# A change to a kernel

A Trainium2 kernel in Tile for eight cores. Each change is traced through the code before it is run; then its result is given, and at the end why.

## The inputs

From the reference program:

~~~python
kernel_name = 'mk_seq_preln_d1_jaxref_r8_c0f5d7'
_drawn_inputs = setup_float32
def setup_float32(seed: int=0):
    np.random.seed(seed)
    _w = jnp.asarray
    def _L0_attn_setup():
        import jax, jax.numpy as jnp
        import numpy as np
        EPS = 1e-08
        def log_g(x):
            return jnp.where(x >= 0, jnp.log(jax.nn.relu(x) + 0.5 + EPS), -jax.nn.softplus(-x) + EPS)
        key = jax.random.key(0)
        k_x, k_w = jax.random.split(key)
        B, S, D, H = (8, 512, 128, 128)
        x_t = jax.random.normal(k_x, (B, S, D), dtype=jnp.float32)
        std = np.sqrt(2.0 / (5.0 * (3 * H)))
        W = jax.random.normal(k_w, (3 * H, D), dtype=jnp.float32) * std
        return {'x_t': x_t, 'W': W}
    _L0_attn_in = _L0_attn_setup()
    def _L0_ffn_setup():
        import jax, jax.numpy as jnp
        import numpy as np
        B, S, D, E, F = (2, 256, 128, 8, 512)
        key = jax.random.key(0)
        k1, k2, k3, k4 = jax.random.split(key, 4)
        x = jax.random.normal(k1, (B, S, D), dtype=jnp.float32)
        gate_w = jax.random.normal(k2, (E, D), dtype=jnp.float32) * 0.02
        w1 = jax.random.normal(k3, (E, D, F), dtype=jnp.float32) * 0.02
        w2 = jax.random.normal(k4, (E, F, D), dtype=jnp.float32) * 0.02
        return {'x': x, 'gate_w': gate_w, 'w1': w1, 'w2': w2}
    _L0_ffn_in = _L0_ffn_setup()
    _d = {'L0_attn_x_t': _L0_attn_in['x_t'], 'L0_attn_W': _L0_attn_in['W'], 'L0_ffn_gate_w': _L0_ffn_in['gate_w'], 'L0_ffn_w1': _L0_ffn_in['w1'], 'L0_ffn_w2': _L0_ffn_in['w2']}
    _x0 = _d['L0_attn_x_t']
    _d['L0_attn_x_t'] = jax.random.normal(jax.random.fold_in(jax.random.key(0), 1), (16, 256, 128), dtype=_x0.dtype)
    del _x0
    return _d
def setup_float32(seed=0):
    import zlib
    import numpy as np
    out = dict(_drawn_inputs(seed))
    spreads = {}
    factors = {}
    for name, (base, spread) in spreads.items():
        noise = np.random.default_rng([zlib.crc32(name.encode()), seed]).standard_normal(out[name].shape)
        drawn = base * np.exp(spread * noise) if base else spread * noise
        out[name] = jnp.asarray(drawn.astype(out[name].dtype))
    for name, factor in factors.items():
        out[name] = (out[name] * factor).astype(out[name].dtype)
    return out
def setup_inputs():
    return {k: jnp.asarray(v).astype(jnp.bfloat16) for k, v in setup_float32(0).items()}
~~~

## The kernel

This version passes the check below.

~~~python
import concourse.bass as bass
from concourse import mybir
from concourse.libnrt import PhysicalAddress
from concourse.replica_groups import get_dma_mask_from_physical, logical_to_physical_core_id
AF = mybir.ActivationFunctionType
OP = mybir.AluOpType
AX = mybir.AxisListType
BF = mybir.dt.bfloat16
F16 = mybir.dt.float16
F32 = mybir.dt.float32
U32 = mybir.dt.uint32
I32 = mybir.dt.int32
ET = mybir.EngineType
B, S, D, E, F = 16, 256, 128, 8, 512
T = 4
C = 64
NS = E * C
NX = D + E + 1
LN_EPS = 1e-05
EPS = 1e-08
def mask_to_root(arm, r):
    base = arm.logical - arm.logical % 8
    node = arm.node_id_4
    return get_dma_mask_from_physical(logical_to_physical_core_id(base + r, node), logical_to_physical_core_id(base, node))
def input_shard_spec():
    return {"L0_attn_x_t": (("core_a", "core_b", "hbm"), None, None)}
def kernel(tc, ins, outs):
    nc = tc.nc
    out = outs[0]
    x_in = ins["L0_attn_x_t"]
    w_in = ins["L0_attn_W"]
    gw_in = ins["L0_ffn_gate_w"]
    w1_in = ins["L0_ffn_w1"]
    w2_in = ins["L0_ffn_w2"]
    with (
        tc.sbuf_pool(name="const", bufs=1) as cp,
        tc.sbuf_pool(name="work", bufs=4) as wp,
        tc.tile_pool(name="psa", bufs=3, space=bass.MemoryType.PSUM) as psa,
        tc.tile_pool(name="psb", bufs=2, space=bass.MemoryType.PSUM) as psb,
        tc.tile_pool(name="psr", bufs=1, space=bass.MemoryType.PSUM) as psr,
        tc.tile_pool(name="psx", bufs=2, space=bass.MemoryType.PSUM) as psx,
    ):
        x = cp.tile([128, 2, 2, D], BF, name="x")
        w = cp.tile([128, 3, D], BF, name="w")
        gw = cp.tile([E, D], BF, name="gw")
        xv = x_in[:, :, :].rearrange("b (p j) d -> b p j d", j=2)
        nc.sync.dma_start(out=x[:, 0], in_=xv[0])
        nc.scalar.dma_start(out=x[:, 1], in_=xv[1])
        nc.sync.dma_start(out=w[:], in_=w_in[:, :].rearrange("(c p) d -> p c d", p=128))
        nc.scalar.dma_start(out=gw[:], in_=gw_in[:, :])
        w1 = cp.tile([128, E, F], BF, name="w1")
        w2 = cp.tile([128, E, 4, D], BF, name="w2")
        for e in range(0, E, 4):
            nc.sync.dma_start(out=w1[:, e : e + 4], in_=w1_in[e : e + 4, :, :].rearrange("e d f -> d e f"))
            nc.sync.dma_start(out=w2[:, e : e + 4], in_=w2_in[e : e + 4, :, :].rearrange("e (p c) d -> p e c d", c=4))
        eps = cp.tile([128, 1], F32, name="eps")
        mhalf = cp.tile([128, 2], F32, name="mhalf")
        onesb = cp.tile([128, 128], BF, name="onesb")
        many = cp.tile([128, 128], BF, name="many")
        ident = cp.tile([128, 128], BF, name="ident")
        identh = cp.tile([128, 128], F16, name="identh")
        aug = cp.tile([128, 2, NX], F32, name="aug")
        tri = cp.tile([128, 128], BF, name="tri")
        iota8 = cp.tile([128, 2, E], F32, name="iota8")
        base = cp.tile([1, 2, E], BF, name="base")
        iotas = cp.tile([128, NS], F16, name="iotas")
        iotap = cp.tile([128, 4], F32, name="iotap")
        every = [cp.tile([128, 8, 2, D], BF, name=f"every{b}") for b in range(2)]
        nc.vector.memset(onesb[:], 1.0)
        nc.vector.memset(eps[:], LN_EPS)
        nc.vector.memset(many[:], 128.0)
        nc.vector.memset(mhalf[:], -0.5)
        for i in range(2):
            nc.vector.memset(aug[:, i, D + E : NX], (-1.0 if i == 0 else 1.0) / D)
        nc.gpsimd.affine_select(out=ident[:], in_=onesb[:], compare_op=OP.is_equal, fill=0.0, base=0,
                                pattern=[[-1, 128]], channel_multiplier=1)
        nc.gpsimd.affine_select(out=tri[:], in_=onesb[:], compare_op=OP.is_gt, fill=0.0, base=0,
                                pattern=[[1, 128]], channel_multiplier=-1)
        nc.gpsimd.iota(iota8[:], pattern=[[0, 2], [1, E]], base=0, channel_multiplier=0, allow_small_or_imprecise_dtypes=True)
        nc.gpsimd.iota(base[:], pattern=[[0, 2], [C, E]], base=0, channel_multiplier=0, allow_small_or_imprecise_dtypes=True)
        nc.gpsimd.iota(iotas[:], pattern=[[1, NS]], base=0, channel_multiplier=0, allow_small_or_imprecise_dtypes=True)
        nc.gpsimd.iota(iotap[:], pattern=[[2 * C, 4]], base=0, channel_multiplier=1, allow_small_or_imprecise_dtypes=True)
        for b in range(2):
            nc.gpsimd.memset(every[b][:].bitcast(F32), 0.0)
        nc.gpsimd.tensor_copy(aug[:, 0, 0:D], ident[:])
        nc.gpsimd.tensor_copy(identh[:], ident[:])
        wT = cp.tile([128, 3, 128], BF, name="wT")
        st = cp.tile([128, 4, 6], F32, name="st")
        mv = cp.tile([128, 4, 2], F32, name="mv")
        sd = cp.tile([128, 4], F32, name="sd")
        rs = cp.tile([128, 4], F32, name="rs")
        xn = cp.tile([128, 4, D], BF, name="xn")
        xnT = [cp.tile([128, S], BF, name=f"xnT{b}") for b in range(2)]
        sp = [cp.tile([128, 2, S], F32, name=f"sp{b}") for b in range(2)]
        dd = [cp.tile([128, S], F32, name=f"d{b}") for b in range(2)]
        gsum = cp.tile([E, 1], F32, name="gsum")
        gm = cp.tile([E, 1], F32, name="gm")
        gwc = cp.tile([E, D], F32, name="gwc")
        xr = cp.tile([128, 4, 128], F32, name="xr")
        fg = [cp.tile([128, S], F32, name=f"fg{b}") for b in range(2)]
        sh = [cp.tile([128, S], F32, name=f"sh{b}") for b in range(2)]
        gg = [cp.tile([128, S], F32, name=f"gg{b}") for b in range(2)]
        v = [cp.tile([128, S], F32, name=f"v{b}") for b in range(2)]
        hT = [cp.tile([128, S], F32, name=f"hT{b}") for b in range(2)]
        res = [cp.tile([128, 2, D], BF, name=f"res{b}") for b in range(2)]
        m8 = [cp.tile([128, 2, 8], F32, name=f"m8{b}") for b in range(2)]
        i8 = [cp.tile([128, 2, 8], U32, name=f"i8{b}") for b in range(2)]
        mask = [cp.tile([128, 2, E], BF, name=f"mask{b}") for b in range(2)]
        tie = [cp.tile([128, 2], BF, name=f"tie{b}") for b in range(2)]
        prod = [cp.tile([128, 2, E], F32, name=f"prod{b}") for b in range(2)]
        slot = [cp.tile([128, 2], F32, name=f"slot{b}") for b in range(2)]
        slot16 = [cp.tile([128, 2], F16, name=f"slot16{b}") for b in range(2)]
        lg = [cp.tile([128, 2, E + 1], F32, name=f"lg{b}") for b in range(2)]
        sq = cp.tile([128, D], BF, name="sq")
        ss = [cp.tile([128, 2], F32, name=f"ss{b}") for b in range(2)]
        vs = [cp.tile([128, 2], F32, name=f"vs{b}") for b in range(2)]
        rs2 = [cp.tile([128, 2], F32, name=f"rs2{b}") for b in range(2)]
        xc = [cp.tile([128, 2, D], BF, name=f"xc{b}") for b in range(2)]
        P = [cp.tile([128, 2, NS], BF, name=f"P{b}") for b in range(2)]
        xs = [[cp.tile([128, NS // n], BF, name=f"xs{b}{i}") for i in range(n)] for b, n in ((0, 2), (1, 1))]
        srow = [cp.tile([128, S], F16, name=f"srow{b}") for b in range(2)]
        PT = [[cp.tile([128, S], BF, name=f"PT{b}{q}") for q in range(4)] for b in range(2)]
        most = cp.tile([1, 1], I32, name="most")
        warm = cp.tile([128, 1], F32, name="warm")
        def stats(b):
            for j in range(2):
                nc.vector.bn_stats(st[:, 2 * b + j], x[:, b, j])
        def spread(b):
            for j in range(2):
                nc.vector.bn_aggr(mv[:, 2 * b + j], st[:, 2 * b + j])
            bs = slice(2 * b, 2 * b + 2)
            nc.scalar.activation(sd[:, bs], mv[:, bs, 1], AF.Sqrt, bias=eps[:])
        def inverse(b):
            bs = slice(2 * b, 2 * b + 2)
            nc.vector.reciprocal(rs[:, bs], sd[:, bs])
        def normed(b, j, eng, pn):
            t = 2 * b + j
            eng.tensor_scalar(xn[:, t], x[:, b, j], mv[:, t, 0:1], rs[:, t : t + 1], op0=OP.subtract, op1=OP.mult)
            nc.tensor.transpose(pn[:, j], xn[:, t], ident[:])
        def gates(b, pn):
            nc.vector.tensor_copy(xnT[b][:].rearrange("d (p j) -> d j p", j=2), pn[:])
            g = psa.tile([128, 2, S], F32, tag="pa", name="gfi")
            for c in range(2):
                nc.tensor.matmul(g[:, c], lhsT=wT[:, c], rhs=xnT[b][:], start=True, stop=True)
            nc.scalar.activation(sp[b][:], g[:], AF.Softplus, scale=-1.0)
        def drive(b, gh):
            nc.vector.scalar_tensor_tensor(gg[b][:], gh[b][:], 0.5 + EPS, sh[b][:], op0=OP.add, op1=OP.max)
        def weigh(b, eng):
            eng.scalar_tensor_tensor(v[b][:], fg[b][:], 1.0, gg[b][:], op0=OP.subtract, op1=OP.mult)
        def scan(b):
            nc.vector.tensor_tensor_scan(hT[b][:], fg[b][:], v[b][:], 0.0, op0=OP.mult, op1=OP.add)
        def add_state(b):
            for j in range(2):
                hj = hT[b][:].rearrange("d (p j) -> d j p", j=2)[:, j]
                nc.tensor.matmul(x1[b][:, j], lhsT=hj, rhs=aug[:, 1], start=False, stop=j == 1)
        def logits(b):
            nc.vector.tensor_copy(lg[b][:], x1[b][:, :, D:NX])
        def peak(b):
            for j in range(2):
                nc.vector.max(m8[b][:, j], lg[b][:, j, 0:E])
        def squares(b, j):
            nc.scalar.activation(sq[:], x1[b][:, j, 0:D], AF.Square, bias=lg[b][:, j, E : E + 1], accum_out=ss[b][:, j : j + 1])
        def rstd(b, js):
            nc.gpsimd.tensor_scalar(vs[b][:, js], ss[b][:, js], 1.0 / D, LN_EPS, op0=OP.mult, op1=OP.add)
            nc.gpsimd.tensor_tensor(rs2[b][:, js], vs[b][:, js], mhalf[:, js], op=OP.pow)
        def onehot(b):
            nc.vector.tensor_tensor(mask[b][:], lg[b][:, :, 0:E], m8[b][:, :, 0:1].to_broadcast([128, 2, E]), op=OP.is_equal)
        def ties(b):
            nc.vector.tensor_tensor(tie[b][:], m8[b][:, :, 0], m8[b][:, :, 1], op=OP.is_equal)
        t = {}
        def first(b):
            pool, tag = ((psr, "pr"), (psb, "pb"))[b]
            rk = t["rk", b] = pool.tile([128, 4, E], F32, tag=tag, name="rk")
            nc.tensor.matmul(rk[:, 0:2], lhsT=onesb[0:1, :], rhs=base[:], start=True, stop=False)
        def rank(b):
            rk = t["rk", b]
            nc.tensor.matmul(rk[:, 0:2], lhsT=tri[:], rhs=mask[b][:], start=False, stop=False)
            nc.tensor.matmul(rk[:, 1], lhsT=onesb[:], rhs=mask[b][:, 0], start=False, stop=b == 0)
            if b == 1:
                for i in range(2):
                    for j in range(2):
                        nc.tensor.matmul(rk[:, 2 + i], lhsT=onesb[:], rhs=mask[i][:, j], start=False, stop=False)
                for i in range(2):
                    nc.tensor.matmul(rk[:, 2 + i, 0:2], lhsT=many[:], rhs=tie[i][:], start=False, stop=i == 1)
        def centre(b):
            for j in range(2):
                nc.scalar.activation(xc[b][:, j], x1[b][:, j, 0:D], AF.Identity, bias=lg[b][:, j, E : E + 1])
        def pick(b):
            nc.vector.tensor_tensor(prod[b][:], mask[b][:], t["rk", b][:, 0:2], op=OP.mult)
        def place(b):
            nc.vector.tensor_reduce(slot[b][:], prod[b][:], axis=AX.X, op=OP.add)
        def place16(b):
            nc.vector.tensor_copy(slot16[b][:], slot[b][:])
        def spread_slots(b):
            psl = t["psl", b] = psr.tile([128, 2, 128], F32, tag="pr", name="psl")
            for j in range(2):
                nc.tensor.matmul(psl[:, j], lhsT=slot16[b][:, j : j + 1].to_broadcast([128, 128]), rhs=identh[:], start=True, stop=True)
        def slotrow(b):
            nc.scalar.copy(srow[b][:], t["psl", b][:].rearrange("p t q -> p (t q)"))
        def sortmat(b, j):
            nc.vector.tensor_scalar(P[b][:, j], iotas[:], slot[b][:, j : j + 1], rs2[b][:, j : j + 1], op0=OP.is_equal, op1=OP.mult)
        def gather(b, j):
            k = len(xs[b])
            n = NS // k
            for i in range(k):
                if j == 0:
                    t["xs", b, i] = psa.tile([128, n], F32, tag="pa", name="pxs")
            for i in range(k):
                nc.tensor.matmul(t["xs", b, i][:], lhsT=xc[b][:, j], rhs=P[b][:, j, i * n : (i + 1) * n], start=j == 0, stop=j == 1)
        def sorted_rows(b, i, eng):
            if eng is nc.scalar:
                eng.copy(xs[b][i][:], t["xs", b, i][:])
            else:
                eng.tensor_copy(xs[b][i][:], t["xs", b, i][:])
        def unsortmat(b, q):
            nc.vector.tensor_scalar(PT[b][q][:], srow[b][:], iotap[:, q : q + 1], None, op0=OP.is_equal)
        def up(b, q):
            h = t["h", b, q] = psa.tile([128, 2, 4, C], F32, tag="pa", name="h")
            for k in range(2):
                e = 2 * q + k
                n = E // len(xs[b])
                for c in range(4):
                    nc.tensor.matmul(h[:, k, c], lhsT=w1[:, e, c::4], rhs=xs[b][e // n][:, (e % n) * C : (e % n + 1) * C],
                                     start=True, stop=True)
        def act(b, q):
            g = t["g", b, q] = wp.tile([128, 2, 4, C], BF, name="g")
            nc.scalar.activation(g[:], t["h", b, q][:], AF.Gelu)
        def down(b, q):
            pool, tag = ((psb, "pb"), (psb, "pb"), (psr, "pr"), (psb, "pb"))[q]
            o = t["o", b, q] = pool.tile([128, D], F32, tag=tag, name="o")
            for c in range(4):
                for k in range(2):
                    nc.tensor.matmul(o[k * C : (k + 1) * C], lhsT=t["g", b, q][:, k, c], rhs=w2[:, 2 * q + k, c], start=c == 0, stop=c == 3)
        def outb(b, q):
            ob = t["ob", b, q] = wp.tile([128, D], BF, name="ob")
            nc.vector.tensor_copy(ob[:], t["o", b, q][:])
        def back(b, q):
            for j in range(2):
                nc.tensor.matmul(x1[b][:, j, 0:D], lhsT=PT[b][q][:, j * 128 : (j + 1) * 128], rhs=t["ob", b, q][:],
                                 start=False, stop=q == 3 and j == 1, skip_group_check=True)
        def result(b, eng):
            if eng is nc.scalar:
                eng.copy(res[b][:], x1[b][:, :, 0:D])
            else:
                eng.tensor_copy(res[b][:], x1[b][:, :, 0:D])
        def largest():
            nc.vector.tensor_reduce(most[:], t["rk", 1][0:1, 2:4].rearrange("p b e -> p (b e)"), axis=AX.X, op=OP.max)
        def every_expert():
            xa = cp.tile([128, 4, D], BF, name="xa")
            xaT = cp.tile([128, 4, 128], BF, name="xaT")
            mf = cp.tile([128, 4, E], F32, name="mf")
            acc = cp.tile([128, 4, D], F32, name="acc")
            for b in range(2):
                for j in range(2):
                    u = 2 * b + j
                    nc.tensor.matmul(x1[b][:, j], lhsT=xr[:, u], rhs=aug[:, 0], start=j == 0, stop=False)
                add_state(b)
                nc.vector.tensor_copy(acc[:, 2 * b : 2 * b + 2], x1[b][:, :, 0:D])
                for j in range(2):
                    nc.vector.max_index(i8[b][:, j], m8[b][:, j], lg[b][:, j, 0:E])
                nc.vector.tensor_tensor(mf[:, 2 * b : 2 * b + 2], iota8[:], i8[b][:, :, 0:1].to_broadcast([128, 2, E]), op=OP.is_equal)
                for j in range(2):
                    u = 2 * b + j
                    nc.vector.tensor_scalar(xa[:, u], xc[b][:, j], rs2[b][:, j : j + 1], None, op0=OP.mult)
                    pa = psb.tile([128, 128], BF, tag="pb", name="pa")
                    nc.tensor.transpose(pa[:], xa[:, u], ident[:])
                    nc.vector.tensor_copy(xaT[:, u], pa[:])
            for e in range(E):
                ga = wp.tile([128, 4, 4, 128], BF, name="ga")
                for c in range(4):
                    ha = psa.tile([128, 4, 128], F32, tag="pa", name="ha")
                    nc.tensor.matmul(ha[:], lhsT=w1[:, e, c::4], rhs=xaT[:], start=True, stop=True)
                    nc.scalar.activation(ga[:, c], ha[:], AF.Gelu)
                for u in range(4):
                    oa = psb.tile([128, D], F32, tag="pb", name="oa")
                    for c in range(4):
                        nc.tensor.matmul(oa[:], lhsT=ga[:, c, u], rhs=w2[:, e, c], start=c == 0, stop=c == 3)
                    nc.vector.scalar_tensor_tensor(acc[:, u], oa[:], mf[:, u, e : e + 1], acc[:, u], op0=OP.mult, op1=OP.add)
            for b in range(2):
                nc.gpsimd.tensor_copy(res[b][:], acc[:, 2 * b : 2 * b + 2])
        def busy(n, pool=psa, tag="pa"):
            pb = pool.tile([128, 512], F32, tag=tag, name="busy")
            for _ in range(n):
                nc.tensor.matmul(pb[:], lhsT=ident[:], rhs=x[:].rearrange("p b j d -> p (b j d)"), start=True, stop=True)
        with tc.manual_schedule(engines={ET.PE, ET.Activation, ET.DVE}):
            pxr = psx.tile([128, 4, 128], BF, tag="px", name="pxr")
            for b in range(2):
                for j in range(2):
                    nc.tensor.transpose(pxr[:, 2 * b + j], x[:, b, j], ident[:])
            pw = psr.tile([128, 3, 128], BF, tag="pr", name="pw")
            for c in range(3):
                nc.tensor.transpose(pw[:, c], w[:, c], ident[:])
            pn = [psb.tile([128, 2, 128], BF, tag="pb", name="pn") for b in range(2)]
            stats(0)
            spread(0)
            stats(1)
            nc.scalar.copy(xr[:], pxr[:])
            inverse(0)
            spread(1)
            nc.scalar.copy(wT[:], pw[:])
            normed(0, 0, nc.vector, pn[0])
            normed(0, 1, nc.vector, pn[0])
            inverse(1)
            normed(1, 0, nc.vector, pn[1])
            normed(1, 1, nc.vector, pn[1])
            gates(0, pn[0])
            gates(1, pn[1])
            nc.vector.tensor_reduce(gsum[:], gw[:], axis=AX.X, op=OP.add)
            nc.vector.tensor_scalar(gm[:], gsum[:], 1.0 / D, None, op0=OP.mult)
            nc.vector.tensor_scalar(gwc[:], gw[:], gm[:], None, op0=OP.subtract)
            gh = [psb.tile([128, S], F32, tag="pb", name="gh") for b in range(2)]
            for b in range(2):
                nc.tensor.matmul(gh[b][:], lhsT=wT[:, 2], rhs=xnT[b][:], start=True, stop=True)
            pg = psr.tile([128, E], F32, tag="pr", name="pg")
            nc.tensor.transpose(pg[:], gwc[:], aug[0:E, 0, 0:E])
            busy(1)
            nc.vector.tensor_copy(aug[:, 0, D : D + E], pg[:])
            nc.vector.tensor_scalar(aug[:, 1, 0 : D + E], aug[:, 0, 0 : D + E], -1.0, None, op0=OP.mult)
            for b in range(2):
                nc.vector.tensor_tensor(dd[b][:], sp[b][:, 0], sp[b][:, 1], op=OP.subtract)
            x1 = []
            for b in range(2):
                xl = psx.tile([128, 2, NX], F32, tag="px", name="x1")
                for j in range(2):
                    nc.tensor.matmul(xl[:, j], lhsT=xr[:, 2 * b + j], rhs=aug[:, 0], start=j == 0, stop=False)
                x1.append(xl)
            for b in range(2):
                nc.scalar.activation(sh[b][:], gh[b][:], AF.Sigmoid)
            for b in range(2):
                nc.scalar.activation(fg[b][:], dd[b][:], AF.Sigmoid, scale=-1.0)
            nc.scalar.activation(warm[:], eps[:], AF.Gelu)
            drive(0, gh)
            drive(1, gh)
            weigh(0, nc.vector)
            weigh(1, nc.vector)
            scan(0)
            scan(1)
            busy(2)
            add_state(0)
            add_state(1)
            plan = [
                (19.90, logits, 0), (20.12, peak, 0), (20.40, onehot, 0), (20.50, logits, 1), (20.60, ties, 0), (20.72, peak, 1),
                (21.00, onehot, 1), (21.10, pick, 0), (21.19, ties, 1), (21.30, place, 0), (21.45, sortmat, 0, 0),
                (21.77, pick, 1), (21.86, place16, 0), (21.91, place, 1), (21.95, sortmat, 0, 1), (22.30, place16, 1), (22.38, largest),
                (22.90, sortmat, 1, 0), (23.23, sortmat, 1, 1),
                (23.70, unsortmat, 0, 0), (23.90, unsortmat, 0, 1), (24.10, unsortmat, 0, 2), (24.30, unsortmat, 0, 3),
                (24.90, sorted_rows, 1, 0, nc.vector), (25.52, unsortmat, 1, 0), (25.72, unsortmat, 1, 1), (25.92, unsortmat, 1, 2),
                (26.12, unsortmat, 1, 3), (26.50, outb, 0, 0), (26.76, outb, 0, 1), (27.02, outb, 0, 2), (27.28, outb, 0, 3),
                (28.20, result, 0, nc.vector), (28.60, outb, 1, 0), (28.86, outb, 1, 1), (29.12, outb, 1, 2), (29.38, outb, 1, 3),
                (20.13, squares, 0, 0), (20.47, squares, 0, 1), (20.82, squares, 1, 0), (21.16, squares, 1, 1), (21.50, centre, 0), (22.00, centre, 1),
                (20.53, rstd, 0, slice(0, 1)), (21.30, rstd, 0, slice(1, 2)), (22.00, rstd, 1, slice(0, 2)),
                (22.83, sorted_rows, 0, 0, nc.scalar), (23.10, sorted_rows, 0, 1, nc.scalar), (23.36, slotrow, 0),
                (23.70, act, 0, 0), (24.18, act, 0, 1), (24.66, act, 0, 2), (25.14, slotrow, 1), (25.40, act, 0, 3), (25.88, act, 1, 0),
                (26.36, act, 1, 1), (26.84, act, 1, 2), (27.32, act, 1, 3), (30.00, result, 1, nc.scalar),
                (20.35, first, 0), (20.36, first, 1), (20.69, rank, 0), (20.90, busy, 1), (21.29, rank, 1), (21.55, busy, 1),
                (22.00, gather, 0, 0), (22.27, busy, 1), (22.50, gather, 0, 1), (22.80, spread_slots, 0), (22.95, busy, 1),
                (23.30, up, 0, 0), (23.56, up, 0, 1), (23.83, up, 0, 2), (24.10, gather, 1, 0), (24.37, gather, 1, 1), (24.65, spread_slots, 1),
                (24.80, up, 0, 3), (25.70, up, 1, 0), (25.95, up, 1, 1), (26.00, down, 0, 0), (26.37, down, 0, 1), (26.63, down, 0, 2), (26.90, down, 0, 3),
                (26.05, up, 1, 2), (27.15, up, 1, 3), (27.45, back, 0, 0), (27.55, back, 0, 1), (27.65, back, 0, 2), (27.75, back, 0, 3),
                (28.10, down, 1, 0), (28.47, down, 1, 1), (28.73, down, 1, 2), (29.00, down, 1, 3),
                (29.30, back, 1, 0), (29.40, back, 1, 1), (29.50, back, 1, 2), (29.60, back, 1, 3),
            ]
            for _, stage, *args in sorted(plan, key=lambda p: p[0]):
                stage(*args)
            n = nc.values_load(most[0:1, 0:1], engines=[ET.PE, ET.Activation, ET.DVE, ET.Pool], min_val=0, max_val=S + S * 128)
        with tc.If(n > C, preferred_fallthrough_block=False):
            every_expert()
        with tc.collective(replica_groups=[list(range(8))], shared_outs=[every[0][:], every[1][:]], sems=2) as cc:
            sems = cc.sems
            for arm in tc.SwitchCoreId([ET.Pool], n=256):
                me = arm.logical % 8
                if me == 0:
                    total = 0
                    for r in range(1, 8):
                        total += bin(mask_to_root(arm, r)).count("1")
                    cc.wait_entry_barrier(synchronizes=[every[0][:], every[1][:]])
                    for b in range(2):
                        cc.wait_inc(sems[b], total, acquire=[every[b][:]])
                else:
                    root = PhysicalAddress.from_phys(logical_to_physical_core_id(arm.logical - me, arm.node_id_4), node_id=arm.node_id_4)
                    for b in range(2):
                        cc.remote_dma(every[b][:, me], res[b][:], remote_sem=sems[b], pid=root.pnc, routing_id=root.rid,
                                      dma_engine_mask=mask_to_root(arm, me))
        ov = out[:, :, :].rearrange("(r b) (p j) d -> b p r j d", r=8, j=2)
        for b in range(2):
            eng = nc.sync if b == 0 else nc.scalar
            eng.dma_start(out=ov[b][:, 0], in_=res[b][:])
            eng.dma_start(out=ov[b][:, 1:4], in_=every[b][:, 1:4])
            eng.dma_start(out=ov[b][:, 4:8], in_=every[b][:, 4:8])
~~~

## The check

Each version is built for the chip and then run in the instruction-level simulator with its race detector on. The run must end, and the outputs must be finite and agree with the reference within bounds. A version can fail by a data race, a semaphore race, a deadlock, NaN or inf, wrong values, a read of memory that it has not written, or a refusal by the build. The simulator fills memory that was never written with NaN and refuses most reads of bytes that still belong to an earlier tile. Tile gives a tile its slot at its first write; tiles of one tag take their slots in the order in which the code first writes them, while other ready work may be reordered; a deadlock over slots is found when the kernel is built.

## Change 1, to the kernel above

~~~diff
--- before.py
+++ after.py
@@ -117,7 +117,7 @@
         rs2 = [cp.tile([128, 2], F32, name=f"rs2{b}") for b in range(2)]
         xc = [cp.tile([128, 2, D], BF, name=f"xc{b}") for b in range(2)]
         P = [cp.tile([128, 2, NS], BF, name=f"P{b}") for b in range(2)]
-        xs = [[cp.tile([128, NS // n], BF, name=f"xs{b}{i}") for i in range(n)] for b, n in ((0, 2), (1, 1))]
+        xs = [[cp.tile([128, NS // n], BF, name=f"xs{b}{i}") for i in range(n)] for b, n in ((0, 2), (1, 2))]
         srow = [cp.tile([128, S], F16, name=f"srow{b}") for b in range(2)]
         PT = [[cp.tile([128, S], BF, name=f"PT{b}{q}") for q in range(4)] for b in range(2)]
         most = cp.tile([1, 1], I32, name="most")
@@ -200,18 +200,23 @@
         def sortmat(b, j):
             nc.vector.tensor_scalar(P[b][:, j], iotas[:], slot[b][:, j : j + 1], rs2[b][:, j : j + 1], op0=OP.is_equal, op1=OP.mult)
         def gather(b, j):
-            k = len(xs[b])
-            n = NS // k
-            for i in range(k):
-                if j == 0:
-                    t["xs", b, i] = psa.tile([128, n], F32, tag="pa", name="pxs")
-            for i in range(k):
-                nc.tensor.matmul(t["xs", b, i][:], lhsT=xc[b][:, j], rhs=P[b][:, j, i * n : (i + 1) * n], start=j == 0, stop=j == 1)
+            if j == 0:
+                if b == 0:
+                    t["xs", b] = [psa.tile([128, NS // 2], F32, tag="pa", name="pxs")[:] for _ in range(2)]
+                else:
+                    pxs = psb.tile([128, NS], F32, tag="pb", name="pxs")
+                    t["xs", b] = [pxs[:, i * 256 : (i + 1) * 256] for i in range(2)]
+                    t["xs", b, "all"] = pxs
+            if b == 0:
+                for i in range(2):
+                    nc.tensor.matmul(t["xs", b][i], lhsT=xc[b][:, j], rhs=P[b][:, j, i * 256 : (i + 1) * 256], start=j == 0, stop=j == 1)
+            else:
+                nc.tensor.matmul(t["xs", b, "all"][:], lhsT=xc[b][:, j], rhs=P[b][:, j], start=j == 0, stop=j == 1)
         def sorted_rows(b, i, eng):
             if eng is nc.scalar:
-                eng.copy(xs[b][i][:], t["xs", b, i][:])
+                eng.copy(xs[b][i][:], t["xs", b][i])
             else:
-                eng.tensor_copy(xs[b][i][:], t["xs", b, i][:])
+                eng.tensor_copy(xs[b][i][:], t["xs", b][i])
         def unsortmat(b, q):
             nc.vector.tensor_scalar(PT[b][q][:], srow[b][:], iotap[:, q : q + 1], None, op0=OP.is_equal)
         def up(b, q):
@@ -343,20 +348,20 @@
                 (21.00, onehot, 1), (21.10, pick, 0), (21.19, ties, 1), (21.30, place, 0), (21.45, sortmat, 0, 0),
                 (21.77, pick, 1), (21.86, place16, 0), (21.91, place, 1), (21.95, sortmat, 0, 1), (22.30, place16, 1), (22.38, largest),
                 (22.90, sortmat, 1, 0), (23.23, sortmat, 1, 1),
-                (23.70, unsortmat, 0, 0), (23.90, unsortmat, 0, 1), (24.10, unsortmat, 0, 2), (24.30, unsortmat, 0, 3),
-                (24.90, sorted_rows, 1, 0, nc.vector), (25.52, unsortmat, 1, 0), (25.72, unsortmat, 1, 1), (25.92, unsortmat, 1, 2),
+                (24.50, unsortmat, 0, 0), (24.60, unsortmat, 0, 1), (24.70, unsortmat, 0, 2), (24.80, unsortmat, 0, 3),
+                (24.40, sorted_rows, 1, 0, nc.vector), (24.41, sorted_rows, 1, 1, nc.vector), (25.52, unsortmat, 1, 0), (25.72, unsortmat, 1, 1), (25.92, unsortmat, 1, 2),
                 (26.12, unsortmat, 1, 3), (26.50, outb, 0, 0), (26.76, outb, 0, 1), (27.02, outb, 0, 2), (27.28, outb, 0, 3),
                 (28.20, result, 0, nc.vector), (28.60, outb, 1, 0), (28.86, outb, 1, 1), (29.12, outb, 1, 2), (29.38, outb, 1, 3),
                 (20.13, squares, 0, 0), (20.47, squares, 0, 1), (20.82, squares, 1, 0), (21.16, squares, 1, 1), (21.50, centre, 0), (22.00, centre, 1),
                 (20.53, rstd, 0, slice(0, 1)), (21.30, rstd, 0, slice(1, 2)), (22.00, rstd, 1, slice(0, 2)),
                 (22.83, sorted_rows, 0, 0, nc.scalar), (23.10, sorted_rows, 0, 1, nc.scalar), (23.36, slotrow, 0),
-                (23.70, act, 0, 0), (24.18, act, 0, 1), (24.66, act, 0, 2), (25.14, slotrow, 1), (25.40, act, 0, 3), (25.88, act, 1, 0),
-                (26.36, act, 1, 1), (26.84, act, 1, 2), (27.32, act, 1, 3), (30.00, result, 1, nc.scalar),
+                (23.70, act, 0, 0), (24.18, act, 0, 1), (24.66, act, 0, 2), (25.20, slotrow, 1), (24.95, act, 0, 3), (25.30, act, 1, 0),
+                (25.50, act, 1, 1), (25.90, act, 1, 2), (26.40, act, 1, 3), (30.00, result, 1, nc.scalar),
                 (20.35, first, 0), (20.36, first, 1), (20.69, rank, 0), (20.90, busy, 1), (21.29, rank, 1), (21.55, busy, 1),
                 (22.00, gather, 0, 0), (22.27, busy, 1), (22.50, gather, 0, 1), (22.80, spread_slots, 0), (22.95, busy, 1),
-                (23.30, up, 0, 0), (23.56, up, 0, 1), (23.83, up, 0, 2), (24.10, gather, 1, 0), (24.37, gather, 1, 1), (24.65, spread_slots, 1),
-                (24.80, up, 0, 3), (25.70, up, 1, 0), (25.95, up, 1, 1), (26.00, down, 0, 0), (26.37, down, 0, 1), (26.63, down, 0, 2), (26.90, down, 0, 3),
-                (26.05, up, 1, 2), (27.15, up, 1, 3), (27.45, back, 0, 0), (27.55, back, 0, 1), (27.65, back, 0, 2), (27.75, back, 0, 3),
+                (23.30, up, 0, 0), (23.56, up, 0, 1), (23.83, up, 0, 2), (23.60, gather, 1, 0), (23.90, gather, 1, 1), (24.30, spread_slots, 1),
+                (24.50, up, 0, 3), (24.90, up, 1, 0), (25.20, up, 1, 1), (26.10, down, 0, 0), (26.20, down, 0, 1), (26.30, down, 0, 2), (26.40, down, 0, 3),
+                (25.60, up, 1, 2), (26.00, up, 1, 3), (27.45, back, 0, 0), (27.55, back, 0, 1), (27.65, back, 0, 2), (27.75, back, 0, 3),
                 (28.10, down, 1, 0), (28.47, down, 1, 1), (28.73, down, 1, 2), (29.00, down, 1, 3),
                 (29.30, back, 1, 0), (29.40, back, 1, 1), (29.50, back, 1, 2), (29.60, back, 1, 3),
             ]
~~~

### Trace

1. The diff, in order.
- `xs`: for b=1 the list becomes two [128, 256] BF tiles instead of one [128, 512]. SBUF bytes are unchanged, at 1024 per partition.
- `gather`: b=0 still takes two [128, 256] F32 tiles of `psa`, tag "pa". b=1 now takes one [128, 512] F32 tile of `psb`, tag "pb", plus two slices of it. Keys become `t["xs", b]` and `t["xs", b, "all"]`.
- `sorted_rows`: reads `t["xs", b][i]`, already an access pattern.
- Plan, DVE: `unsortmat(0, *)` moves to 24.50–24.80. `sorted_rows(1, 0)` and `(1, 1)` go to 24.40 and 24.41.
- Plan, Activation: `act(0,3)` 24.95, `slotrow(1)` 25.20, `act(1,0..3)` 25.30, 25.50, 25.90, 26.40.
- Plan, PE: `gather(1,*)` 23.60 and 23.90, `spread_slots(1)` 24.30, `up(0,3)` 24.50, `up(1,0..3)` 24.90, 25.20, 25.60, 26.00, `down(0,0..3)` 26.10 to 26.40.

2. Shapes and names. In `up`, `n = E // len(xs[b])` gives 4 for both b. Expert 0 reads `xs[1][0]` columns 0–63, expert 3 reads 192–255, expert 4 reads `xs[1][1]` columns 0–63, and expert 7 reads 192–255. `P[1]` columns 0–511 land in `pxs` 0–511, and slice i covers i*256 to i*256+255. Every column of both `xs[1]` tiles is written by the two `sorted_rows(1, *)` calls before `up(1, *)` reads it. No wrong index here.

3. Operand legality of `gather(1, j)`. The output is 512 fp32 columns, 2048 bytes, exactly one bank, which the Trainium skill's PSUM page gives as the limit for one matmul. j=0 has `start=True` and j=1 has `start=False, stop=True`, so the accumulation is one group alone in its bank. DVE reads PSUM and writes SBUF, which is legal. Total banks stay at 3+2+1+2 = 8.

4. Does the new "pb" tile jam `psb` (2 slots)? First writes in order: `pn`×2, `gh`×2, `rk` of b=1 (20.36), `pxs` (23.60), `o(0,0)`, `o(0,1)`, `o(0,3)`, then the b=1 ones.
- `rk` takes one slot; `pxs` takes the other, free since `drive` read `gh`.
- `o(0,0)` needs `rk` released; the last reader is `largest` at DVE 22.38.
- `o(0,1)` needs `pxs` released; the readers are DVE 24.40 and 24.41, which wait on `gather(1,1)` at PE 23.90, which in turn needs `sortmat(1,1)` at DVE 23.23 and `centre(1)`.
- `o(0,3)` needs `outb(0,0)` at DVE 26.50, which needs only `down(0,0)`.
None of these waits points forward on its own queue, so this tag closes.

5. Tag "pr" (1 slot): `rk` of b=0, `psl` 0 (22.80), `psl` 1 (24.30), `o(0,2)` (26.30). `psl` 1 waits for `slotrow(0)` at Activation 23.36. `o(0,2)` waits for `slotrow(1)` at Activation 25.20, which follows `act(0,3)`, which waits for `up(0,3)` at PE 24.50. All of that precedes PE 26.30. The single bank is handed on in time.

6. Tag "pa" (3 slots) in the PE order after the change. `gather(0,0)` takes two, `busy` at 22.27 takes the third, `busy` at 22.95 follows, then `up(0,0)`, `up(0,1)`, `up(0,2)`. These need the `xs` tiles of b=0 evacuated by `sorted_rows(0, *)` at Activation 22.83 and 23.10, which depend on PE 22.50. With three `h` tiles holding the slots:
- `up(0,3)` needs `act(0,0)`.
- `up(1,0)` needs `act(0,1)`.
- `up(1,1)` needs `act(0,2)`.
- `up(1,2)` needs `act(0,3)`.
- `up(1,3)` needs `act(1,0)`, the fifth `act`.
The first four waits are for Activation work that depends only on earlier PE work. The fifth is followed next.

7. Can `act(1,0)` run before PE passes `up(1,3)`? It writes `g = t["g", b, q] = wp.tile([128, 2, 4, C], BF, name="g")`, and `wp` has `bufs=4`. All eight `g` tiles share that tag. `act(0,0)` to `act(0,3)` fill the four slots. The fifth, g(1,0), must have a slot released by a reader of g(0,*). The only readers are `lhsT=t["g", b, q][:, k, c]` in `down`, and the first of them is `down(0,0)` at PE 26.10. `ob` and `ga` carry other names and lend no slot.

8. The order on PE is `(25.60, up, 1, 2), (26.00, up, 1, 3)` and then `(26.10, down, 0, 0)`. `tc.manual_schedule(engines={ET.PE, ET.Activation, ET.DVE})` covers both queues, and the sorted plan issues them in that order. The cycle is:
- PE at `up(1,3)` waits for a "pa" slot, the oldest being h(1,0), released by `act(1,0)`.
- Activation at `act(1,0)` waits for a "g" slot, released by `down(0,0)`.
- `down(0,0)` stands behind `up(1,3)` on PE.

9. Could another "pa" slot be free instead? At that point the three slots hold h(1,0), h(1,1) and h(1,2). Their readers are `act(1,0)`, `act(1,1)` and `act(1,2)`, all at or behind the stuck Activation instruction. The `busy` tiles and b=0 `xs` tiles were already recycled. Moving b=1's `pxs` out of "pa" adds no fourth slot.

10. Check of the same count against the old plan, which must come out free: there `down(0,0)` stands at 26.00, before `up(1,2)` at 26.05 and `up(1,3)` at 27.15. Only `up(1,0)` and `up(1,1)` come before it, needing `act(0,1)` and `act(0,2)`. So `act(1,0)` got its `g` slot before PE needed it. The changed times reverse that order.

11. Remaining places. On DVE, `unsortmat(0, *)` at 24.50 needs `srow[0]` from Activation 23.36 and precedes its reader `back(0, *)`. `unsortmat(1, *)` at 25.52 needs `slotrow(1)` at 25.20. Both orders hold. `every_expert` does not touch the new names.

12. Weighing: data, shapes, banks and the new "pb" tile come out consistent. The one fault is the ring between the three "pa" slots and the four "g" slots, which depends on no timing, given that the manual schedule keeps the printed order. The forecast is a deadlock over slots, expected to be found when the kernel is built.

Verdict before the run: it deadlocks (chance of passing: 6 in 100).

### Result

The version deadlocked.

~~~text
concourse.bass_interp.DeadlockException: Deadlock detected!
Tile g_454 (needed by I-455, InstActivation from kernel.py::232) is waiting for a slot of tag 'g' (without tag= or offset=, a tile's tag is its name) of pool 'work' (bufs=4); all of that tag's slots are held by g_399, g_411, g_429, g_442.
Tile h_472 (needed by I-473, InstMatmult from kernel.py::228) is waiting for a slot of tag 'pa' of pool 'psa' (bufs=3); all of that tag's slots are held by h_433, h_445, h_459.
If the tiles on a line above must be live at the same time, raise bufs= for their tag or give some of them another tag.
Core 0, ins I-457, InstActivation from kernel.py::232 deadlocked waiting for instruction I-455, InstActivation from kernel.py::232 to start in instruction I-457
Core 0, ins I-470, InstActivation from kernel.py::232 deadlocked waiting for instruction I-457, InstActivation from kernel.py::232 to start in instruction I-470
Core 0, ins I-474, InstMatmult from kernel.py::228 deadlocked waiting for instruction I-473, InstMatmult from kernel.py::228 to start in instruction I-474
Core 0, ins I-475, InstMatmult from kernel.py::228 deadlocked waiting for instruction I-473, InstMatmult from kernel.py::228 to start in instruction I-475
Core 0, ins I-477, InstMatmult from kernel.py::228 deadlocked waiting for instruction I-475, InstMatmult from concourse/kernel
~~~

## Trying a fix

Steps 7 and 8 found it: g_454 is the tile of `act(1,0)`, shut out by g_399, g_411, g_429 and g_442 of b=0, and h_472 is the tile of `up(1,3)`, shut out by h_433, h_445 and h_459. `down(0,0)`, which would free g_399, stands behind on PE.

~~~diff
--- before.py
+++ after.py
@@ -361,5 +361,5 @@
                 (22.00, gather, 0, 0), (22.27, busy, 1), (22.50, gather, 0, 1), (22.80, spread_slots, 0), (22.95, busy, 1),
                 (23.30, up, 0, 0), (23.56, up, 0, 1), (23.83, up, 0, 2), (23.60, gather, 1, 0), (23.90, gather, 1, 1), (24.30, spread_slots, 1),
-                (24.50, up, 0, 3), (24.90, up, 1, 0), (25.20, up, 1, 1), (26.10, down, 0, 0), (26.20, down, 0, 1), (26.30, down, 0, 2), (26.40, down, 0, 3),
+                (24.50, up, 0, 3), (24.90, up, 1, 0), (25.20, up, 1, 1), (25.95, down, 0, 0), (26.20, down, 0, 1), (26.30, down, 0, 2), (26.40, down, 0, 3),
                 (25.60, up, 1, 2), (26.00, up, 1, 3), (27.45, back, 0, 0), (27.55, back, 0, 1), (27.65, back, 0, 2), (27.75, back, 0, 3),
                 (28.10, down, 1, 0), (28.47, down, 1, 1), (28.73, down, 1, 2), (29.00, down, 1, 3),
~~~

At 25.95 `down(0,0)` precedes `up(1,3)` at 26.00. It needs `act(0,0)` and the "pb" slot of `rk`, so it frees a "g" slot, `act(1,0)` runs and h(1,0) is released. `act(1,1)` to `act(1,3)` follow `down(0,1)` to `down(0,3)`, which need only b=0 `act` calls, `slotrow(1)` and `outb(0,0)`. First writes in "pb" keep their order and no space is added. A hidden later fault is the remaining risk, and a small one. Chance of passing: 93 in 100.

The patched version passed the check.

The run confirms that `down(0,0)` at 25.95 cures the deadlock; the patched version was not run on a chip. It gives up the placing of `up(1,3)` ahead of all `down` work. A fifth "g" slot is another place. "which need only b=0 `act` calls, `slotrow(1)` and `outb(0,0)`" is false: `down(0,1)` also needs `sorted_rows(1,0)` and `(1,1)`, which free `pxs`, and each `down` reads `w2`.

## Why change 1 failed

The deciding rule comes from the code and the message: the tiles of a tag share its `bufs` slots, and the manual schedule keeps the order of each engine listed in `engines=`, so on such an engine a wait for a slot cannot be met by a release that stands later on the waiting queue, or that depends on work standing there. In the kernel before the change `down(0,0)` at 26.00 preceded `up(1,3)` at 27.15, the only `up` whose "pa" slot waits for `act(1,0)`, which protected it. There `up(1,2)` needed only `act(0,3)`.

On a chip. The build stops while the instructions are being ordered, so no program exists and nothing reaches a chip.

The trace in hindsight. The forecast was right, by the real cause. Steps 7 and 8 decided it.

Step 10 is incomplete in "needing `act(0,1)` and `act(0,2)`". In the old plan `pxs` of b=1 also took a "pa" slot before `up(0,3)`, so by `up(1,1)` slots had to be freed by `sorted_rows(1,0)` as well as by `act(0,0)`, `act(0,1)` and `act(0,2)`. Its conclusion stands, since `down(0,0)` precedes `up(1,3)` there.

The holders in the message confirm step 9. The patched version passed with "g" still at four slots, so the first run hid no second fault.

To carry over. When a manual plan moves producers ahead of the stage that frees their consumers' tiles, count the slots of every tag along the chain, here "pa" and "g" together, and look for a release that stands later on the waiting engine's own queue, or that depends through another engine on work standing there.
